# A change to a kernel

A Trainium2 kernel in raw Bass. Each change is traced through the code before it is run; then its result is given, and at the end why.

## The inputs

From the reference program:

~~~python
kernel_name = 'mk_gnn_resnorm_d2_gnn_r8_96c75d'
~~~

The reference program's inputs, by name, type and shape:

~~~text
x: float32 [12500, 64]
src: int32 [412500]
dst: int32 [412500]
edge_attr_2: float32 [412500, 2]
edge_attr_64: float32 [412500, 64]
L1_gnn_flux_Wh: float32 [3, 64, 64]
L1_gnn_flux_bh: float32 [3, 64]
L1_gnn_flux_Wo: float32 [64, 128]
L1_gnn_flux_bo: float32 [128]
L1_gnn_flux_ln_w: float32 [128]
L1_gnn_flux_ln_b: float32 [128]
L1_gnn_a_Wh: float32 [3, 64, 64]
L1_gnn_a_bh: float32 [3, 64]
L1_gnn_a_Wo: float32 [64, 64]
L1_gnn_a_bo: float32 [64]
L1_gnn_a_ln_w: float32 [64]
L1_gnn_a_ln_b: float32 [64]
~~~

## The kernel

This version passes the check below. Parts that the changes do not touch are left out, as marked.

~~~python
from contextlib import ExitStack, contextmanager
import concourse.bass as bass
import concourse.mybir as mybir
F32 = mybir.dt.float32
BF16 = mybir.dt.bfloat16
I32 = mybir.dt.int32
U8 = mybir.dt.uint8
FP8 = mybir.dt.float8e4
ALU = mybir.AluOpType
ACT = mybir.ActivationFunctionType
AX = mybir.AxisListType.X
P = 128
N = 12500
E = 412500
C = 64
K = 16
NB = 4
CH = -(-E // (P * K))
T = CH * K
EP = P * T
J = -(-N // P)
NP = P * J
# ... lines 23 to 29 stand in the diff
MANY = 4
PAIRS = J // 2
GN = 8
# ... lines 33 to 41 left out
N_LAST = N - (J - 1) * P
W4 = 2 * C + 2
ROW = 5 * C
JG = 14
NG = J // JG
GP = 8
PADP = max(p for p in range(1, P + 1) if 2 * (EP - E) % p == 0)
EPS = 1e-5
PAD_DST = 128 * P - 1
HE = 1024
TL = HE // P
HS = -(-E // HE)
SUB = HE // 2
SUBS = 2 * HS
ER = 4 * HE
RR = -(-E // ER)
# ... lines 58 to 67 left out
PARTS = GC // GB
BLKS = HQ * PARTS
RN = 4
# ... lines 71 to 77 stand in the diff
DONE = (HS - RB - (HS - RB) % RB - DONE_LAG * RB) // RB
DONE_PEEL = RB + (HS - RB) % RB + DONE_LAG * RB
HG = JG // 2
BLK2 = BLK + SLOTS + 8
J0 = 2 * DONE
JL = J - J0
assert 0 < DONE < PAIRS - 1 and JL > 1 and HS - RB > DONE_PEEL
CLEARS = 101
LONE_AT = (HS - 1) % RB
LONE_FIRST = LONE_AT + RB
LONES = (HS - LONE_FIRST + RB - 1) // RB
# ... lines 89 to 113 left out
def chunks(eng, body, total=CH, ring=NB, more=0):
# ... lines 115 to 132 left out
    def sem(name):
        held.append(nc.alloc_semaphore(name))
        return held[-1]
# ... lines 136 to 138 left out
class Chain:
    def __init__(self, eng, sem):
        self.eng, self.sem, self.base, self.n = eng, sem, 0, 0
    def link(self, ins):
        self.n += 1
        ins.then_inc(self.sem, 1)
        self.eng.wait_ge(self.sem, self.base + self.n)
    def at(self, base):
        self.base, self.n = base, 0
def build_program(nc, x, src, dst, nvec, fWh, fbh, fWo, fbo, flw, flb, aWh, abh, aWo, abo, alw, alb, out):
    scratch = lambda name, shape, dt=F32: nc.dram_tensor(name, shape, dt).ap()
    X = scratch("x_layer", (NP, C))
    XP = scratch("x_parts", (P, J * 3 * C), BF16)
    X1 = scratch("x_mid", (NP, C))
    S = scratch("running", (EP, C))
# ... lines 154 to 161 left out
    SRC2 = scratch("src_split", (EP, 2), BF16)
# ... lines 163 to 165 left out
    NEAR16 = scratch("near_ids", (RR * ER,), BF16)
# ... lines 167 to 171 left out
    with top:
        sb = lambda name, shape, dt=F32: top.enter_context(nc.sbuf_tensor(name, shape, dt))
# ... lines 174 to 186 left out
        picked = held.enter_context(nc.sbuf_tensor("picked", [P, PICKS, 2, SLOTS, 2], BF16))
        with ExitStack() as ctx:
# ... lines 189 to 195 left out
            src_in, dst_written = early_sem("early_src_in"), early_sem("early_dst_written")
# ... lines 197 to 200 left out
        with nc.If(general == 0):
            nc.all_engine_barrier()
            with semaphores(nc) as ahead_sem, nc.sbuf_tensor("edge_et", [P, RB, 4, TL], F32) as et:
                et_in = [ahead_sem(f"edge_et_in{b}") for b in range(2)]
                with ExitStack() as ctx:
                    x_parts = [ctx.enter_context(nc.sbuf_tensor(f"x_parts{i}", [P, J, 3 * C], BF16)) for i in range(2)]
# ... lines 207 to 243 left out
def prepare(nc, src, dst, DST, wide_src, dst_f, src_in, dst_written, ident, eps_col, ones, node_ramp, rises, row_key):
    with semaphores(nc) as sem_, ExitStack() as ctx:
        sem = lambda name: sem_(f"prep_{name}")
        sb = lambda name, shape, dt=F32: ctx.enter_context(nc.sbuf_tensor(f"prep_{name}", shape, dt))
        dst_i = sb("dst_i", [P, T], I32)
        firsts = sb("firsts", [P, NBLK])
        rise = sb("rise", [P, P])
        rises_ps = ctx.enter_context(nc.psum_tensor("rises_ps", [P, NBLK], F32))
        padded, src_padded, loaded, consts, order, pool_order = (
            sem(n) for n in ("padded", "src_padded", "loaded", "consts", "order", "pool_order"))
        firsts_ready, rises_seen, tables = (sem(n) for n in ("firsts_ready", "rises_seen", "tables"))
        mid = slice(NEAR, NEAR + T)
        block = ctx.enter_context(nc.Block())
        def bring_in(eng, own, e, signal, padded, count):
# ... lines 258 to 264 stand in the diff
            bring_in(sp, dst_i, dst, loaded, padded, 1)
            sp.wait_ge(tables, 1)
            sp.dma_start(DST[0:EP].rearrange("(p t) -> p t", p=P), dst_f).then_inc(dst_written, 16)
# ... lines 268 to 274 stand in the diff
                act.dma_start(wide_src[r.start + 1:r.stop + 1, 0:NEAR], rows[r, :]).then_inc(src_in, 16)
        @block.gpsimd
        def _(pool):
            o = Chain(pool, pool_order)
            o.link(pool.memset(rise[:, :], 0.0))
            o.link(pool.affine_select(out=rise[:, :], in_=rise[:, :], compare_op=ALU.not_equal, fill=1.0,
                                      base=0, pattern=[[-1, P]], channel_multiplier=1))
            pool.affine_select(out=rise[:, :], in_=rise[:, :], compare_op=ALU.not_equal, fill=-1.0,
                               base=1, pattern=[[-1, P]], channel_multiplier=1).then_inc(consts, 1)
# ... lines 284 to 291 left out
            pool.affine_select(out=ident[:, :], in_=ident[:, :], compare_op=ALU.not_equal, fill=1.0,
                               base=0, pattern=[[-1, P]], channel_multiplier=1).then_inc(consts, 1)
# ... lines 294 to 299 left out
        def _(dve):
            o = Chain(dve, order)
# ... lines 302 to 308 stand in the diff
            dve.memset(rises[:, NBLK:NBLK + 1], 1.0)
            for g in range(NG):
                dve.tensor_scalar(row_key[:, g:g + 1], dst_f[:, 0:1], -float(g * JG * P), None, ALU.add).then_inc(order, 1)
            o.n += NG
            dve.wait_ge(order, o.n)
            o.link(dve.memset(row_key[0:1, :], -float(NP)))
            dve.wait_ge(rises_seen, 1)
            o.link(dve.tensor_copy(rises[:, 0:NBLK], rises_ps[:, :]))
def prepare_general(nc, src, dst, nvec, NV, B, src_sb, keep, ident, ones, first_dst, lead_idx, goes_on, passes, ends_here):
    with semaphores(nc) as sem_, ExitStack() as ctx:
        sem = lambda name: sem_(f"all_{name}")
        sb = lambda name, shape, dt=F32: ctx.enter_context(nc.sbuf_tensor(f"all_{name}", shape, dt))
# ... lines 321 to 329 left out
        cleared, zeroed, loaded, listed, order, diag_ready, rows_seen, nv_done, b_zero = (
            sem(n) for n in ("cleared", "zeroed", "loaded", "listed", "order", "diag_ready", "rows_seen", "nv_done", "b_zero"))
        block = ctx.enter_context(nc.Block())
        @block.sync
        def _(sp):
            sp.wait_ge(cleared, 2)
            for own, e in ((dst_i[:, :], dst), (src_sb[:, :], src)):
                sp.dma_start(own[0:P - 1, :], e[0:(P - 1) * T].rearrange("(p t) -> p t", p=P - 1)).then_inc(loaded, 16)
                sp.dma_start(own[P - 1:P, 0:E_LAST], e[(P - 1) * T:E].rearrange("(p t) -> p t", p=1)).then_inc(loaded, 16)
# ... lines 339 to 351 left out
        def _(pool):
            pool.memset(zeros[:, :], 0.0).then_inc(zeroed, 1)
            pool.iota(part_row[:, :], pattern=[[1, 1]], base=0, channel_multiplier=T,
                      allow_small_or_imprecise_dtypes=True).then_inc(listed, 1)
# ... lines 356 to 360 left out
        def _(dve):
            o = Chain(dve, order)
            dve.memset(dst_i[:, :], PAD_DST).then_inc(cleared, 1)
# ... lines 364 to 368 left out
            dve.wait_ge(loaded, 64)
            o.link(dve.tensor_copy(dst_f[:, :], dst_i[:, :]))
            dve.tensor_scalar(diag[:, 0:P], ident[:, :], dst_f[:, 0:1], None, ALU.mult).then_inc(diag_ready, 1)
            dve.tensor_scalar(diag[:, P:2 * P], ident[:, :], dst_f[:, T - 1:T], None, ALU.mult).then_inc(diag_ready, 1)
# ... lines 373 to 376 left out
            dve.wait_ge(listed, 1)
# ... lines 378 to 386 left out
def find_nodes(nc, x, src, dst, nvec, XP, DST, SRC2, ET, NEAR16, BASE, BASE_F, work_buf, nv_buf, wide_src, src_in, dst_written,
               src_f, node_ramp, rises, row_key, ident, ones, cnt, has, rcnt, end_idx, start_idx, beyond, src_at, near_at, slot_at, picked):
    with semaphores(nc) as sem_, ExitStack() as ctx:
        sem = lambda name: sem_(f"find_{name}")
        sb = lambda name, shape, dt=F32: ctx.enter_context(nc.sbuf_tensor(f"find_{name}", shape, dt))
        node_id, start, at = sb("node_id", [P, J]), sb("start", [P, J + 1]), sb("at", [P, PAIRS])
# ... lines 393 to 397 left out
        hit = [sb(f"hit{i}", [P, HG, n]) for i, n in enumerate((BLK, BLK2))]
# ... lines 399 to 404 left out
        first_at, span_gap, past = sb("first_at", [1, 2 * HQ], I32), sb("span_gap", [1, 2 * HQ]), sb("past", [P, 1])
        tile_low = sb("tile_low", [P, 2 * HQ])
# ... lines 407 to 419 stand in the diff
        split, low, mid = same2[:, :].rearrange("p (t c) -> p t c", c=2), src_f[:, NEAR:NEAR + T].bitcast(I32), slice(NEAR, NEAR + T)
        end_ps, any_ps = (ctx.enter_context(nc.psum_tensor(n, [P, J], F32)) for n in ("end_ps", "any_ps"))
        banks = [ctx.enter_context(nc.psum_tensor(f"bank{i}", [P, 512], F32)) for i in range(6)]
        edge_ps = [b[:, 0:4 * RR].rearrange("p (t r) -> p t r", t=4) for b in banks[2:4]]
# ... lines 424 to 438 stand in the diff
        lanes_ready, placed = sem("lanes_ready"), sem("placed")
# ... lines 440 to 445 stand in the diff
            o = Chain(pool, pool_order)
            pool.iota(node_id[:, :], pattern=[[P, J]], base=0, channel_multiplier=1,
                      allow_small_or_imprecise_dtypes=True).then_inc(consts, 1)
            pool.iota(even_id[:, :], pattern=[[2 * P, PAIRS]], base=0, channel_multiplier=2,
                      allow_small_or_imprecise_dtypes=True).then_inc(consts, 1)
            pool.iota(odd_id[:, :], pattern=[[2 * P, PAIRS]], base=1, channel_multiplier=2,
                      allow_small_or_imprecise_dtypes=True).then_inc(consts, 1)
            pool.iota(done_by[:, :], pattern=[[RB * HE, DONE]], base=(DONE_PEEL - STORE_LAG) * HE, channel_multiplier=0,
# ... lines 454 to 458 left out
            pool.affine_select(out=down[:, :], in_=down[:, :], compare_op=ALU.not_equal, fill=1.0,
                               base=-1, pattern=[[-1, P]], channel_multiplier=1).then_inc(consts, 1)
            pool.memset(wrap[0:1, P - 1:P], 1.0).then_inc(consts, 1)
            o.link(pool.memset(place_of[:, :, :, :], 0.0))
            for k in range(2):
                for i in range(2):
                    pool.affine_select(out=place_of[:, k, i, :], in_=place_of[:, k, i, :], compare_op=ALU.not_equal, fill=1.0,
                                       base=k * P - i, pattern=[[1, P]], channel_multiplier=-2).then_inc(consts, 1)
            pool.wait_ge(dst_written, 32)
            for g in range(NG):
                pool.wait_ge(found, g + 1)
# ... lines 470 to 475 stand in the diff
                for i in range(2):
# ... lines 477 to 482 stand in the diff
            pe.wait_ge(consts, 11)
            for g in range(NG):
# ... lines 485 to 491 left out
            for k in range(NG):
                pe.wait_ge(lanes_ready, k + 1)
                for half in range(2):
                    for i in range(2):
                        mm = pe.matmul(start_ps[:, half, :], place_of[:, half, i, :], lane_start[:, i, k * HG:(k + 1) * HG],
                                       start=(i == 0), stop=(i == 1))
# ... lines 498 to 504 stand in the diff
                    turn = 8 * k + g
                    if turn >= 2:
                        pe.wait_ge(e_taken, turn - 1)
                    for t in range(4):
                        cols = slice((4 * u + t) * P, (4 * u + t + 1) * P)
                        of = e_src_f[:, cols] if f == 0 else e_near[:, cols] if f == 1 else e_nv[:, k % 2, cols, f - 2]
                        mm = pe.transpose(edge_ps[turn % 2][:, t, :], of, ident[0:RR, 0:RR])
                    mm.then_inc(e_turned, 1)
# ... lines 513 to 516 left out
            pe.matmul(any_ps[:, 0:1], ones[:, :], big[:, :], start=True, stop=True).then_inc(told, 1)
        @block.scalar
        def _(act):
# ... lines 520 to 526 stand in the diff
                    act.dma_start(to[0:96, :], rows[0:96, cols]).then_inc(e_in[b], 16)
                    act.dma_start(to[96:RR - 1, :], rows[96:RR - 1, cols]).then_inc(e_in[b], 16)
                    if over(k):
                        act.dma_start(to[RR - 1:RR, 0:over(k)], e[(RR - 1) * ER + k * HE:(RR - 1) * ER + k * HE + over(k)]
                                      .rearrange("(r t) -> r t", r=1)).then_inc(e_in[b], 16)
                rows = nvec[0:(RR - 1) * ER, :].rearrange("(r t) d -> r t d", t=ER)
                act.dma_start(e_nv[0:96, b, :, :], rows[0:96, cols, :]).then_inc(e_in[b], 16)
                act.dma_start(e_nv[96:RR - 1, b, :, :], rows[96:RR - 1, cols, :]).then_inc(e_in[b], 16)
                if over(k):
                    act.dma_start(e_nv[RR - 1:RR, b, 0:over(k), :], nvec[(RR - 1) * ER + k * HE:(RR - 1) * ER + k * HE + over(k), :]
                                  .rearrange("(r t) d -> r t d", r=1)).then_inc(e_in[b], 16)
            act.wait_ge(after_clear, 1)
# ... lines 539 to 548 stand in the diff
                    f, u = g // 2, g % 2
                    turn = 8 * k + g
                    act.wait_ge(e_turned, turn + 1)
                    to = work[:, b, :, f * TL + 4 * u:f * TL + 4 * u + 4]
                    if f == 0:
                        to = to.bitcast(I32)
                    act.activation(to, edge_ps[turn % 2][:, :, :].rearrange("p t r -> p r t"), ACT.Copy).then_inc(e_taken, 1)
                act.wait_ge(e_taken, 8 * k + 8)
# ... lines 557 to 565 stand in the diff
            act.wait_ge(e_based, 32)
            act.wait_ge(e_near_out, 16 * 8)
            act.wait_ge(e_stored, 16 * 4)
# ... lines 569 to 593 stand in the diff
            sp.wait_ge(spans, 1)
            for t in range(2 * HQ):
                at_edge = sp.value_load(first_at[0:1, t:t + 1], min_val=0, max_val=E - SPAN)
# ... lines 597 to 599 left out
        def _(dve):
            o = Chain(dve, order)
            dve.wait_ge(consts, 11)
# ... lines 603 to 623 stand in the diff
                o.link(dve.tensor_scalar(low, wide_src[:, mid], 7, None, ALU.logical_shift_right))
                o.link(dve.tensor_copy(split[:, :, 1], low))
# ... lines 626 to 657 stand in the diff
                if d == 1:
                    dve.wait_ge(src_out, 16)
                into = same_sum if d == 1 else same
                o.link(dve.tensor_tensor(into, src_f[:, NEAR:NEAR + T], src_f[:, NEAR - d:NEAR - d + T], ALU.is_equal))
                if d > 1:
                    o.link(dve.tensor_tensor(same_sum, same_sum, same, ALU.add))
            def gaps():
                dve.wait_ge(e_after, 32)
                oe.link(dve.tensor_tensor(gap[:, 0:7], base[:, 1:8], base[:, 0:7], ALU.subtract))
# ... lines 667 to 671 left out
                dve.sem_inc(e_tables, 1)
# ... lines 673 to 675 left out
            for g in range(NG):
# ... lines 677 to 680 left out
                for b, tiles in enumerate(in_bank):
                    own, n = slice(tiles[0], tiles[-1] + 1), len(tiles)
                    lanes = slice(g * HG + tiles[0], g * HG + tiles[-1] + 1)
                    o.link(dve.tensor_tensor(less[:, own, :], rows_of(g, b)[:, :, 0:NBLK], even_id[:, lanes].unsqueeze(2).broadcast_to([P, n, NBLK]), ALU.is_lt))
                    o.link(dve.tensor_scalar(at[:, lanes], rows_of(g, b)[:, :, NBLK], -1.0, float(T), ALU.add, ALU.mult))
                dve.sem_inc(row_used, 1)
                o.link(dve.tensor_reduce(t[:, js], less[:, :, :], AX, ALU.add))
# ... lines 688 to 695 stand in the diff
                dve.wait_ge(fetched[g], 16 * HG)
                for i, (ids, n) in enumerate(((even_id, BLK), (odd_id, BLK2))):
                    o.link(dve.tensor_tensor(hit[i][:, :, :], near[:, lanes, 0:n], ids[:, lanes].unsqueeze(2).broadcast_to([P, HG, n]), ALU.is_lt))
                    o.link(dve.tensor_reduce(t[:, lanes], hit[i][:, :, :], AX, ALU.add))
# ... lines 700 to 702 left out
                o.link(dve.tensor_copy(start[:, js].rearrange("p (m k) -> p k m", k=2), start_ps))
                o.link(dve.tensor_copy(slot_at[:, js], start[:, js]))
                if g == 1:
# ... lines 706 to 718 stand in the diff
            o.link(dve.tensor_scalar(span_high, ids, 7, None, ALU.logical_shift_right))
            o.link(dve.tensor_scalar(span_base, ids, float(J), None, ALU.mult))
            o.link(dve.scalar_tensor_tensor(ids, span_high, -float(P * J - 1), span_base, ALU.mult, ALU.add))
            o.link(dve.tensor_copy(span_base, span_dst))
            o.link(dve.tensor_tensor(near_at[:, :, :].rearrange("p k (i c) -> p k i c", i=2),
                                     span_base.rearrange("p (k i c) -> p k i c", i=2, c=GC),
                                     tile_low[:, :].rearrange("p (k i) -> p k i", i=2).unsqueeze(3).broadcast_to([P, HQ, 2, GC]), ALU.subtract))
# ... lines 726 to 741 left out
            dve.tensor_tensor(big[:, :], big[:, :], most[:, :], ALU.add).then_inc(asked, 1)
# ... lines 743 to 755 left out
def gather_rows(pool, XP, src_at, rows, used, fetched, before, ahead=None):
# ... lines 757 to 768 left out
def first_layer(nc, SRC2, A, XP, XP2, parts, rcnt, cnt, ident, src_at, near_at, slot_at, picked, values, win):
    now, new = parts
    with semaphores(nc) as sem_, ExitStack() as ctx:
        sem = lambda name: sem_(f"one_{name}")
        sb = lambda name, shape, dt=F32: ctx.enter_context(nc.sbuf_tensor(f"one_{name}", shape, dt))
        value = sb("value", [P, 2 * J])
        slot = sb("slot", [P, 2, 2, P], BF16)
        slot_id, mask, high_base = sb("slot_id", [P, SLOTS]), sb("mask", [P, 2, SLOTS], BF16), sb("high_base", [P, 1])
# ... lines 777 to 780 left out
        xp = sb("xp", [P, 2, 3, C], BF16)
        rows = sb("rows", [P, 2, 2 * GB, 3 * C], BF16)
# ... lines 783 to 789 left out
        listed, hot_ready, counted, taken, issued, storing = (
            sem(n) for n in ("listed", "hot_ready", "counted", "taken", "issued", "storing"))
        summed, made, order, values_set = (sem(n) for n in ("summed", "made", "order", "values_set"))
        sel_ready, used, edge_made, edge_order, tabled = (sem(n) for n in ("sel_ready", "used", "edge_made", "edge_order", "tabled"))
        x_in = [sem(f"x_in{g}") for g in range(NG)]
# ... lines 795 to 797 left out
        def _(pool):
            pool.iota(value[:, :], pattern=[[1, 2 * J]], base=0, channel_multiplier=0,
                      allow_small_or_imprecise_dtypes=True).then_inc(listed, 1)
            pool.iota(slot_id[:, :], pattern=[[1, SLOTS]], base=0, channel_multiplier=0,
                      allow_small_or_imprecise_dtypes=True).then_inc(listed, 1)
# ... lines 803 to 841 left out
        def _(dve):
            o = Chain(dve, order)
            oe = Chain(dve, edge_order)
            om = Chain(dve, mask_order)
            dve.wait_ge(listed, 2)
# ... lines 847 to 867 left out
            def trim(h):
                om.at(h.c)
                own = picked[:, h.place % PICKS, :, :, 0]
# ... lines 871 to 874 left out
                dve.scalar_tensor_tensor(own, own, 1.0, mask[:, :, :], ALU.add, ALU.mult).then_inc(masked, 1)
# ... lines 876 to 901 left out
        def _(pe):
# ... lines 903 to 915 left out
            def step(h, more=True):
                for s in range(QUADS):
# ... lines 918 to 931 left out
                    if s == 2:
                        if early(h, 2):
                            for g in range(NG):
                                pe.wait_ge(x_in[g], 16)
# ... lines 936 to 953 left out
        def _(act):
            for g in range(NG):
                cols = slice(g * JG * 3 * C, (g + 1) * JG * 3 * C)
                act.dma_start(now[:, g * JG:(g + 1) * JG, :].rearrange("p j c -> p (j c)"), XP[:, cols]).then_inc(x_in[g], 16)
            def list_slots(h):
# ... lines 959 to 963 left out
                act.activation(slot[:, h.b, 1, :], turned_ps[:, 1, :], ACT.Identity, bias=high_base[:, 0:1]).then_inc(slots_ready, 1)
            def step(h, more=True):
# ... lines 966 to 968 left out
                for s in range(QUADS):
# ... lines 970 to 972 left out
                    act.activation(to, count[s % 2][:, :, 0:4 * J].rearrange("p b (n v) -> p v b n", n=2),
                                   ACT.Copy, saturate=True).then_inc(taken, 1)
# ... lines 975 to 993 left out
        i, at = (m * 2 * GB + e) // GC, (m * 2 * GB + e) % GC
# ... lines 995 to 997 left out
def split3(o, dve, whole, parts, rest):
    o.link(dve.tensor_copy(parts[0], whole))
    o.link(dve.tensor_tensor(rest, whole, parts[0], ALU.subtract))
    o.link(dve.tensor_copy(parts[1], rest))
    o.link(dve.tensor_tensor(rest, rest, parts[1], ALU.subtract))
    o.link(dve.tensor_copy(parts[2], rest))
# ... lines 1004 to 1010 left out
        self.at = 2 * (h.fifth - 1) if edge else 2 * h.c + 2 * HQ
# ... lines 1012 to 1020 left out
def later_layers(nc, A, XP2, XP3, parts, rcnt, src_at, near_at, values, win, x, T5, X1, Y3, eps_col, ident,
                 fWh, fbh, fWo, fbo, flw, flb, aWh, alw, alb, ET, et, et_in):
    with semaphores(nc) as sem_, ExitStack() as ctx:
        sem = lambda name: sem_(f"two_{name}")
        sb = lambda name, shape, dt=F32: ctx.enter_context(nc.sbuf_tensor(f"two_{name}", shape, dt))
        xw, rest = sb("xw", [P, 2, C]), sb("rest", [P, 2, C])
        xp = sb("xp", [P, 2, 3, C], BF16)
        rows = sb("rows", [P, PARTS, 2 * GB, 3 * C], BF16)
# ... lines 1029 to 1054 left out
        cleared, loaded, setup = sem("cleared"), sem("loaded"), sem("setup")
        names = "squares rooted normed turned x_ready h_ready m_ready y_ready y_done o_ready o_used sq_ready var2 std_ready row_done y3_done"
        sems = {k: sem(k) for k in names.split()}
        row_stored = [sem(f"row_stored{b}") for b in range(RN)]
        x_in = [sem(f"x_in{b}") for b in range(RN)]
# ... lines 1060 to 1067 left out
        def _(act):
            def set_up():
                act.wait_ge(cleared, 3)
                for half in range(2):
                    r = slice(C * half, C * half + C)
                    for i in range(3):
                        act.dma_start(W[r, i, r], fWh[i, :, :]).then_inc(loaded, 16)
                        act.dma_start(bh[r, i:i + 1], fbh[i, :].rearrange("(c o) -> c o", o=1)).then_inc(loaded, 16)
                    act.dma_start(WY[r, r], aWh[0, :, :]).then_inc(loaded, 16)
                    act.dma_start(wo[r, :], fWo).then_inc(loaded, 16)
                for t, a in ((bo, fbo), (flw_b, flw), (flb_b, flb), (alw_b, alw), (alb_b, alb)):
                    act.dma_start(t[:, :], a.partition_broadcast(P)).then_inc(loaded, 16)
# ... lines 1080 to 1091 left out
            def flux_root(n):
                act.wait_ge(sems["var2"], n + 1)
                act.activation(ssq[:, :], ssq[:, :], ACT.Sqrt, bias=eps_col[:, 0:1], scale=1.0 / (2 * C)).then_inc(sems["std_ready"], 1)
            def node(it, final=False):
# ... lines 1096 to 1098 left out
                act.activation(stat[:, :], stat[:, :], ACT.Sqrt, bias=eps_col[:, 0:1], scale=1.0 / C).then_inc(sems["rooted"], 1)
# ... lines 1100 to 1104 left out
                act.activation(xT[:, :], tp, ACT.Copy).then_inc(sems["x_ready"], 1)
# ... lines 1106 to 1118 left out
        def _(sp):
            def load(h, layer):
                b = (h.b2 + layer) % 2
                if not layer and early(h, 2):
                    return
                sp.wait_ge(summed, layer * DP + h.c - 1)
                sp.dma_start(win[:, b, :, :, :].rearrange("p h j n -> p (h j n)"), A[bass.ds(pair_of(h, layer) * P, P), :]).then_inc(brought[b], 16)
# ... lines 1126 to 1163 left out
        def _(pe):
# ... lines 1165 to 1169 left out
            def first(it):
# ... lines 1171 to 1187 left out
            def step(h, layer, ending=False):
# ... lines 1189 to 1201 left out
                for at in range(2 * J):
                    half, j = at // J, at % J
# ... lines 1204 to 1222 left out
        def _(dve):
            o = Chain(dve, order)
            oe = Chain(dve, edge_order)
# ... lines 1226 to 1271 left out
            base = oi.n
# ... lines 1273 to 1276 left out
            def flux_in(m, slot, turn, full):
# ... lines 1278 to 1285 left out
                part = [y3[:, slot, :, i, :] for i in range(3)]
# ... lines 1287 to 1310 left out
            def norm(it, sums, done, final=False):
                if not final:
                    oi.at(base + it.n * LINKS - (LINKS - FIRST_LINKS) if from_item(it, 1) else base)
                own = xn[:, it.slot, :, :]
# ... lines 1315 to 1363 left out
def bring(nc, X, x3):
    with semaphores(nc) as sem, nc.Block() as block:
        loaded = sem("x3_loaded")
# ... lines 1367 to 1372 left out
        sem = lambda name: sem_(f"{tag}_{name}")
        sb = lambda name, shape, dt=F32: ctx.enter_context(nc.sbuf_tensor(f"{tag}_{name}", shape, dt))
        rows = sb("rows", [P, NB, K, C])
# ... lines 1376 to 1436 left out
    sem = lambda name: sem_(f"{tag}_m_{name}")
    sb = lambda name, shape, dt=F32: ctx.enter_context(nc.sbuf_tensor(f"{tag}_m_{name}", shape, dt))
# ... lines 1439 to 1466 left out
        pool.indirect_dma_start(S, bass.IndirectOffsetOnAxis(ap=lead_idx[:, 0:1], axis=0), carried[:, 0:width], None,
                                compute_op=ALU.add).then_inc(mended, 16)
# ... lines 1469 to 1472 left out
        sem = lambda name: sem_(f"{tag}_{name}")
        sb = lambda name, shape, dt=F32: ctx.enter_context(nc.sbuf_tensor(f"{tag}_{name}", shape, dt))
# ... lines 1475 to 1533 left out
def edge_pass(nc, src, LONE, T5, X1, Y3, ET, et, et_in, NEAR16, BASE, BASE_F, ACC, ident, eps_col, aWh, abh, aWo, abo, cnt, alw, alb, out):
# ... lines 1535 to 1537 left out
    with semaphores(nc) as sem_, ExitStack() as ctx:
        sem = lambda name: sem_(f"edge_{name}")
        sb = lambda name, shape, dt=F32: ctx.enter_context(nc.sbuf_tensor(f"edge_{name}", shape, dt))
        ps = lambda name, shape: ctx.enter_context(nc.psum_tensor(f"edge_{name}", shape, F32))
        rows = sb("rows", [P, RB, TL, W5])
# ... lines 1543 to 1574 left out
        node_sums, own = sb("node_sums", [P, 2, SC]), sb("own", [P, 2, W5])
# ... lines 1576 to 1584 left out
        sums_ps, part, kept = ps("sums_ps", [P, 512]), ps("part", [P, TL, C]), ps("kept", [P, 512])
# ... lines 1586 to 1616 left out
        def store(eng, h, u, at=None):
# ... lines 1618 to 1627 left out
        def _(sp):
            L = sems["loaded"]
            sp.dma_start(base_i[:, :], BASE.rearrange("(o s) -> o s", o=1)[:, 0:SUBS + 2]).then_inc(sems["base_in"], 16)
            first = src[LONE_FIRST * HE:(LONE_FIRST + (LONES - 1) * RB) * HE].rearrange("(k t) -> k t", t=RB * HE)[:, 0:P]
# ... lines 1632 to 1653 left out
            bases = []
# ... lines 1655 to 1925 left out
        def _(dve):
# ... lines 1927 to 1950 left out
            dve.wait_ge(sems["loaded"], n_loaded)
# ... lines 1952 to 1971 left out
            base = o.n
# ... lines 1973 to 2086 left out
            oe = Chain(dve, sems["order_e"])
# ... lines 2088 to 2106 left out
def node_mlps(nc, x, x3, X1, T4, B, start_idx, eps_col, ident, fWh, fbh, fWo, fbo, flw, flb, aWh, alw, alb):
    PAD_J = -(-J // GP) * GP
    NGP = PAD_J // GP
    with semaphores(nc) as sem_, ExitStack() as ctx:
        sem = lambda name: sem_(f"mlp_{name}")
        sb = lambda name, shape, dt=F32: ctx.enter_context(nc.sbuf_tensor(f"mlp_{name}", shape, dt))
        ps = lambda name, shape: ctx.enter_context(nc.psum_tensor(f"mlp_{name}", shape, F32))
# ... lines 2114 to 2141 left out
        real = [min(GP, J - g * GP) for g in range(NGP)]
        @block.sync
        def _(sp):
            L = sems["loaded"]
# ... lines 2146 to 2178 left out
            dve.wait_ge(sems["loaded"], n_loaded)
# ... lines 2180 to 2291 left out
def flux_pass(nc, T4, B, NV, S4, src_sb, keep, first_dst, run_end, ident, eps_col, aWh, abh, aWo, abo):
    Q = K // 2
    H = K * C // 512
    with semaphores(nc) as sem_, ExitStack() as ctx:
        sem = lambda name: sem_(f"flux_{name}")
        sb = lambda name, shape, dt=F32: ctx.enter_context(nc.sbuf_tensor(f"flux_{name}", shape, dt))
        ps = lambda name, shape: ctx.enter_context(nc.psum_tensor(f"flux_{name}", shape, F32))
        rows = sb("rows", [P, NB, K, ROW])
# ... lines 2300 to 2339 left out
            L = sems["loaded"]
# ... lines 2341 to 2471 left out
        def _(dve):
# ... lines 2473 to 2478 left out
            dve.wait_ge(sems["loaded"], n_loaded)
# ... lines 2480 to 2488 left out
            base = o.n
# ... lines 2490 to 2512 left out
            def combine(h):
# ... lines 2514 to 2539 left out
                first = run[:, h.b2, :, 0]
# ... lines 2541 to 2554 left out
def final(nc, S4, T4, X1, out, run_end, carried, ident, goes_on, passes, ends_here, lead_idx, end_idx,
          has, cnt, eps_col, alw, alb):
    with semaphores(nc) as sem_, ExitStack() as ctx:
        sem = lambda name: sem_(f"fin_{name}")
        sb = lambda name, shape, dt=F32: ctx.enter_context(nc.sbuf_tensor(f"fin_{name}", shape, dt))
        sums = sb("sums", [P, 2, JG, W4])
        own = sb("own", [P, 2, JG, 2 * C])
# ... lines 2562 to 2567 left out
        mended, order, loaded, squares, rooted, used, done, stored = (
# ... lines 2569 to 2653 left out
~~~

## The check

Each version is built for the chip and then run in the instruction-level simulator with its race detector on. The run must end, and the outputs must be finite and agree with the reference within bounds. A version can fail by a data race, a semaphore race, a deadlock, NaN or inf, wrong values, a read of memory that it has not written, or a refusal by the build. The simulator fills memory that was never written with NaN and refuses most reads of bytes that still belong to an earlier tile.

## Change 1, to the kernel above

~~~diff
--- before.py
+++ after.py
@@ -23,7 +23,9 @@
 SLOTS = 64
 BLK = 32
 NBLK = T // BLK
-NEAR = 7
+NEAR = 5
+XR = 4
+STRETCH = 101
 PICKS = 5
 PICKED = 3
 TB = 512 // (NBLK + 1)
@@ -71,7 +73,7 @@
 X_Y, X_F0, X_N, X_F1, X_W, X_B = 0, C, 2 * C, 2 * C + 2, 3 * C + 2, 4 * C + 2
 S_W, S_U, S_N = 0, C, 2 * C
 assert SUBS + 2 <= RR * ER // SUB and RR < P and RR > 96 and NP >= N + NW
-assert J % JG == 0 and CH > NB and P == 128 and J < P and T % BLK == 0 and 2 * SLOTS == P and JG % 2 == 0
+assert J % JG == 0 and CH > NB and P == 128 and J < P and T % BLK == 0 and T % STRETCH == 0 and STRETCH >= SLOTS and 2 * SLOTS == P and JG % 2 == 0
 assert GC % GB == 0 and BLKS == DP - 1 and DP % 2 == 1 and BLKS % 2 == 0 and PARTS == 5
 DONE_LAG = 3
 STORE_LAG = 12
@@ -258,7 +260,8 @@
             rows = e[0:(P - 1) * T].rearrange("(p t) -> p t", p=P - 1)
             eng.dma_start(own[0:96, :], rows[0:96, :]).then_inc(signal, 16)
             eng.wait_ge(padded, count)
-            eng.dma_start(own[96:P - 1, :], rows[96:P - 1, :]).then_inc(signal, 16)
+            eng.dma_start(own[96:112, :], rows[96:112, :]).then_inc(signal, 16)
+            eng.dma_start(own[112:P - 1, :], rows[112:P - 1, :]).then_inc(signal, 16)
             eng.dma_start(own[P - 1:P, 0:E_LAST], e[(P - 1) * T:E].rearrange("(p t) -> p t", p=1)).then_inc(signal, 16)
         @block.sync
         def _(sp):
@@ -268,7 +271,7 @@
             sp.dma_start(DST[EP:EP + BLK2].rearrange("(p t) -> p t", p=1), dst_f[P - 1:P, E_LAST:E_LAST + BLK2]).then_inc(dst_written, 16)
         @block.scalar
         def _(act):
-            act.wait_ge(loaded, 48)
+            act.wait_ge(loaded, 64)
             bring_in(act, wide_src[:, mid], src, src_in, src_padded, 2)
             rows = src[0:(P - 1) * T].rearrange("(p t) -> p t", p=P - 1)[:, T - NEAR:T]
             for r in (slice(0, 112), slice(112, P - 1)):
@@ -302,7 +305,7 @@
             dve.memset(dst_i[96:P, E_LAST:T], PAD_DST).then_inc(padded, 1)
             dve.memset(wide_src[0:1, 0:NEAR], -1).then_inc(src_padded, 1)
             dve.memset(eps_col[:, :], EPS)
-            dve.wait_ge(loaded, 48)
+            dve.wait_ge(loaded, 64)
             dve.tensor_copy(dst_f, dst_i[:, :]).then_inc(tables, 1)
             dve.wait_ge(tables, 1)
             dve.tensor_copy(firsts[:, :], dst_f.rearrange("p (b e) -> p b e", e=BLK)[:, :, 0]).then_inc(firsts_ready, 1)
@@ -407,13 +410,14 @@
         done_by, late = sb("done_by", [1, DONE]), flat[0:1, 4 * 2 * HQ * GC:4 * 2 * HQ * GC + DONE]
         e_dst, e_src = sb("e_dst", [RR, 2, HE], I32), sb("e_src", [RR, 2, HE], I32)
         e_nv = nv_buf[0:RR, :].rearrange("r (b e d) -> r b e d", b=2, d=2)
-        e_dst_f, e_src_f, e_near, e_near16 = sb("e_dst_f", [RR, HE]), sb("e_src_f", [RR, HE]), sb("e_near", [RR, HE]), sb("e_near16", [RR, HE], BF16)
+        e_src_f, e_near, e_near16 = sb("e_src_f", [RR, HE]), sb("e_near", [RR, HE]), sb("e_near16", [RR, HE], BF16)
+        base_below = sb("base_below", [RR, 8])
         base, base_i, after, gap = sb("base", [RR, 8]), sb("base_i", [RR, 8], I32), sb("after", [RR, 2], I32), sb("gap", [RR, 8])
         wide = sb("wide", [P, 1])
-        hits, most, t, u, end = sb("hits", [P, NBLK]), sb("most", [P, 1]), sb("t", [P, J]), sb("u", [P, J]), sb("end", [P, J])
+        hits, most, t, u, end = sb("hits", [P, T // STRETCH]), sb("most", [P, 1]), sb("t", [P, J]), sb("u", [P, J]), sb("end", [P, J])
         big = sb("big", [P, 1])
         real = sb("real", [P, 1])
-        x0 = sb("x0", [P, 2, JG, C])
+        x0 = sb("x0", [P, XR, JG, C])
         xp = sb("xp", [P, 2, JG, 3 * C], BF16)
         same2 = sb("same2", [P, 2 * T], BF16)
         same, same_sum = same2[:, 0:T], same2[:, T:2 * T]
@@ -424,15 +428,16 @@
         start_ps = banks[5][:, 0:JG].rearrange("p (k m) -> p k m", k=2)
         in_bank = [range(k, min(k + TB, HG)) for k in range(0, HG, TB)]
         rows_of = lambda g, b: banks[g % 2 * 3 + b][:, 0:TB * (NBLK + 1)].rearrange("p (j c) -> p j c", j=TB)[:, 0:len(in_bank[b]), :]
-        e_order, e_clear, e_ready, e_turned, e_taken, e_stored, e_near_out, e_based, e_tables, e_after, after_clear = (
-            sem(n) for n in ("e_order", "e_clear", "e_ready", "e_turned", "e_taken", "e_stored", "e_near_out", "e_based",
+        e_order, e_clear, e_turned, e_taken, e_stored, e_near_out, e_based, e_tables, e_after, after_clear = (
+            sem(n) for n in ("e_order", "e_clear", "e_turned", "e_taken", "e_stored", "e_near_out", "e_based",
                              "e_tables", "e_after", "after_clear"))
         e_in = [sem(f"e_in{b}") for b in range(2)]
         consts, order, pool_order, starts, ends, asked, told, slots_in, slots_listed = (
             sem(n) for n in ("consts", "order", "pool_order", "starts", "ends", "asked", "told", "slots_in", "slots_listed"))
-        x_in, x_out = ([sem(f"{n}{b}") for b in range(2)] for n in ("x_in", "x_out"))
+        x_in, x_out = [sem(f"x_in{b}") for b in range(XR)], [sem(f"x_out{b}") for b in range(2)]
+        x_cast, x_less, x_masked, based, near_cast = (sem(n) for n in ("x_cast", "x_less", "x_masked", "based", "near_cast"))
         spans, spans_in = sem("spans"), sem("spans_in")
-        x_clear, x_split = sem("x_clear"), sem("x_split")
+        x_clear = sem("x_clear")
         flagged, row_seen, row_used = (sem(n) for n in ("flagged", "row_seen", "row_used"))
         found = sem("found")
         src_split, src_out = sem("src_split"), sem("src_out")
@@ -440,6 +445,8 @@
         fetched = [sem(f"fetched{g}") for g in range(NG)]
         block = ctx.enter_context(nc.Block())
         over = lambda k: max(0, min(HE, E_ROW - k * HE))
+        x_order = [(g, i) for first in range(0, NG, 2) for i in range(3) for g in range(first, min(first + 2, NG))]
+        x_step = lambda g, i: 1 + [at for at in x_order if i == 2 or at[1] < 2].index((g, i))
         n_edges = lambda k: sum(16 * 3 * (3 if over(i) else 2) for i in range(k % 2, k + 1, 2))
         @block.gpsimd
         def _(pool):
@@ -470,6 +477,12 @@
                 for j in range(g * HG, (g + 1) * HG):
                     pool.indirect_dma_start(near[:, j, :], None, DST.rearrange("(e o) -> e o", o=1),
                                             bass.IndirectOffsetOnAxis(ap=near_idx[:, j:j + 1], axis=0)).then_inc(fetched[g], 16)
+            def clear(k):
+                pool.wait_ge(e_turned, 8 * k + 8)
+                pool.memset(e_dst[96:RR, k, :], PAD_DST).then_inc(e_clear, 1)
+                pool.memset(e_src[96:RR, k, :], 0).then_inc(e_clear, 1)
+                pool.memset(e_nv[96:RR, k, :, :], 0.0).then_inc(e_clear, 1)
+            clear(0)
             pool.wait_ge(slots_listed, 1)
             pool.wait_ge(src_out, 16)
             for q in range(PICKED):
@@ -477,6 +490,7 @@
                     j = 2 * (HQ + q) + i
                     pool.indirect_dma_start(picked[:, q, i, :, :].rearrange("p s c -> p (s c)"), None, SRC2,
                                             bass.IndirectOffsetOnAxis(ap=slot_at[:, j:j + 1], axis=0)).then_inc(slots_in, 16)
+            clear(1)
             pool.wait_ge(slots_in, 16 * 2 * PICKED)
         @block.tensor
         def _(pe):
@@ -498,7 +512,7 @@
                 mm.then_inc(placed, 1)
                 if k >= 4:
                     continue
-                pe.wait_ge(e_ready, k + 1)
+                pe.wait_ge(near_cast, 5 * (k + 1))
                 pe.wait_ge(e_in[k % 2], n_edges(k))
                 for g in range(8):
                     f, u = g // 2, g % 2
@@ -520,7 +534,7 @@
             def load(k):
                 b = k % 2
                 if k >= 2:
-                    act.wait_ge(e_clear, k - 1)
+                    act.wait_ge(e_clear, 3 * (k - 1))
                 cols = slice(k * HE, (k + 1) * HE)
                 for to, e in ((e_dst[:, b, :], dst), (e_src[:, b, :], src)):
                     rows = e[0:(RR - 1) * ER].rearrange("(r t) -> r t", t=ER)
@@ -539,10 +553,40 @@
             act.dma_start(after[0:RR - 2, :], dst[ER:(RR - 1) * ER].rearrange("(r t) -> r t", t=ER)[:, 0:2]).then_inc(e_after, 16)
             act.dma_start(after[RR - 2:RR - 1, :], dst[(RR - 1) * ER:(RR - 1) * ER + 2].rearrange("(r t) -> r t", t=2)).then_inc(e_after, 16)
             act.wait_ge(dst_written, 32)
+            def edges(k):
+                b = k % 2
+                act.wait_ge(e_in[b], n_edges(k))
+                act.wait_ge(based, k + 1)
+                if k:
+                    act.wait_ge(e_turned, 8 * k)
+                    act.wait_ge(e_near_out, 32 * k)
+                for u in range(2):
+                    half, below = slice(u * SUB, (u + 1) * SUB), base_below[:, 2 * k + u:2 * k + u + 1]
+                    act.activation(e_near[:, half], e_dst[:, b, half], ACT.Identity, bias=below).then_inc(near_cast, 1)
+                    act.activation(e_near16[:, half], e_dst[:, b, half], ACT.Identity, bias=below).then_inc(near_cast, 1)
+                act.activation(e_src_f[:, :], e_src[:, b, :], ACT.Copy).then_inc(near_cast, 1)
+            def split_x():
+                part = lambda g, i: xp[:, g % 2, :, i * C:(i + 1) * C]
+                for first in range(0, NG, 2):
+                    for i in range(3):
+                        for g in range(first, min(first + 2, NG)):
+                            if i == 0:
+                                act.wait_ge(x_in[g % XR], 16 * (g // XR + 1 + (g == NG - 1)))
+                                if g == NG - 1:
+                                    act.wait_ge(x_masked, 1)
+                                if g >= 2:
+                                    act.wait_ge(x_out[g % 2], 16 * (g // 2))
+                            else:
+                                act.wait_ge(x_less, x_step(g, i - 1))
+                            act.activation(part(g, i), x0[:, g % XR, :, :], ACT.Copy).then_inc(x_cast, 1)
             for k in range(2):
                 load(k)
+            edges(0)
+            split_x()
             for k in range(4):
                 b = k % 2
+                if k:
+                    edges(k)
                 if k >= 2:
                     act.wait_ge(e_stored, 16 * (k - 1))
                 for g in range(8):
@@ -557,9 +601,10 @@
                 act.dma_start(ET[:, k, :], work[:, b, :, :].rearrange("p r f -> p (r f)")).then_inc(e_stored, 16)
                 if k < 2:
                     load(k + 2)
-                edges = NEAR16.rearrange("(r t) -> r t", t=ER)[:, k * HE:(k + 1) * HE]
+                listed = NEAR16.rearrange("(r t) -> r t", t=ER)[:, k * HE:(k + 1) * HE]
+                act.wait_ge(near_cast, 5 * (k + 1))
                 for r in (slice(0, 96), slice(96, RR)):
-                    act.dma_start(edges[r, :], e_near16[r, :]).then_inc(e_near_out, 16)
+                    act.dma_start(listed[r, :], e_near16[r, :]).then_inc(e_near_out, 16)
             act.wait_ge(e_tables, 1)
             act.dma_start(BASE.rearrange("(r s) -> r s", r=RR), base_i[:, :]).then_inc(e_based, 16)
             act.dma_start(BASE_F.rearrange("(r s) -> r s", r=RR), base[:, :]).then_inc(e_based, 16)
@@ -569,25 +614,25 @@
         @block.sync
         def _(sp):
             def load(g):
-                if g >= 2:
-                    sp.wait_ge(x_split, g - 1)
+                if g >= XR:
+                    sp.wait_ge(x_cast, x_step(g - XR, 2))
                 elif g == 0:
                     sp.wait_ge(x_clear, 1)
                 whole = min(JG, J - 1 - g * JG)
-                sp.dma_start(x0[:, g % 2, 0:whole, :],
-                             x[g * JG * P:(g * JG + whole) * P, :].rearrange("(j p) c -> p j c", p=P)).then_inc(x_in[g % 2], 16)
+                sp.dma_start(x0[:, g % XR, 0:whole, :],
+                             x[g * JG * P:(g * JG + whole) * P, :].rearrange("(j p) c -> p j c", p=P)).then_inc(x_in[g % XR], 16)
                 if whole < JG:
-                    sp.dma_start(x0[0:N_LAST, g % 2, JG - 1, :], x[(J - 1) * P:N, :]).then_inc(x_in[g % 2], 16)
-            for g in range(NG + 1):
-                if g < NG:
-                    load(g)
-                if g == 1:
-                    sp.wait_ge(src_split, 2)
-                    sp.dma_start(SRC2.rearrange("(p t) c -> p (t c)", p=P), split.rearrange("p t c -> p (t c)")).then_inc(src_out, 16)
-                if g:
-                    sp.wait_ge(x_split, g)
-                    sp.dma_start(XP[:, (g - 1) * JG * 3 * C:g * JG * 3 * C],
-                                 xp[:, (g - 1) % 2, :, :].rearrange("p j c -> p (j c)")).then_inc(x_out[(g - 1) % 2], 16)
+                    sp.dma_start(x0[0:N_LAST, g % XR, JG - 1, :], x[(J - 1) * P:N, :]).then_inc(x_in[g % XR], 16)
+            for g in range(XR):
+                load(g)
+            sp.wait_ge(src_split, 2)
+            sp.dma_start(SRC2.rearrange("(p t) c -> p (t c)", p=P), split.rearrange("p t c -> p (t c)")).then_inc(src_out, 16)
+            for g in range(NG):
+                sp.wait_ge(x_cast, x_step(g, 2))
+                sp.dma_start(XP[:, g * JG * 3 * C:(g + 1) * JG * 3 * C],
+                             xp[:, g % 2, :, :].rearrange("p j c -> p (j c)")).then_inc(x_out[g % 2], 16)
+                if g + XR < NG:
+                    load(g + XR)
             for b in range(2):
                 sp.wait_ge(x_out[b], 16 * len(range(b, NG, 2)))
             sp.wait_ge(src_out, 16)
@@ -603,21 +648,23 @@
             o.link(dve.memset(start[:, J:J + 1], float(E)))
             dve.memset(after[:, :], N - 1).then_inc(after_clear, 1)
             dve.memset(wide[:, :], 0.0)
-            dve.memset(x0[:, (NG - 1) % 2, :, :], 0.0).then_inc(x_clear, 1)
+            dve.memset(x0[:, (NG - 1) % XR, :, :], 0.0).then_inc(x_clear, 1)
             o.link(dve.tensor_scalar(real[:, :], node_id[:, J - 1:J], float(N), None, ALU.is_lt))
             def split_x():
-                for g in range(NG):
-                    b = g % 2
-                    n_in = g // 2 + 1 + (g == NG - 1)
-                    dve.wait_ge(x_in[b], 16 * n_in)
-                    if g >= 2:
-                        dve.wait_ge(x_out[b], 16 * (g // 2))
-                    if g == NG - 1:
-                        o.link(dve.tensor_scalar(x0[:, b, JG - 1, :], x0[:, b, JG - 1, :], real[:, 0:1], None, ALU.mult))
-                    split3(o, dve, x0[:, b, :, :], [xp[:, b, :, i * C:(i + 1) * C] for i in range(3)], x0[:, b, :, :])
-                    dve.sem_inc(x_split, 1)
+                def mask():
+                    g = NG - 1
+                    dve.wait_ge(x_in[g % XR], 16 * (g // XR + 2))
+                    dve.tensor_scalar(x0[:, g % XR, JG - 1, :], x0[:, g % XR, JG - 1, :], real[:, 0:1], None, ALU.mult).then_inc(x_masked, 1)
+                for first in range(0, NG, 2):
+                    if first == NG - 1:
+                        mask()
+                    for i in range(2):
+                        for g in range(first, min(first + 2, NG)):
+                            dve.wait_ge(x_cast, x_step(g, i))
+                            own = x0[:, g % XR, :, :]
+                            dve.tensor_tensor(own, own, xp[:, g % 2, :, i * C:(i + 1) * C], ALU.subtract).then_inc(x_less, 1)
             def split_src():
-                dve.wait_ge(src_in, 16 * 5)
+                dve.wait_ge(src_in, 16 * 6)
                 o.link(dve.tensor_scalar(low, wide_src[:, mid], P - 1, None, ALU.bitwise_and))
                 o.link(dve.tensor_copy(split[:, :, 0], low))
                 dve.sem_inc(src_split, 1)
@@ -626,32 +673,17 @@
                 dve.sem_inc(src_split, 1)
                 o.link(dve.tensor_copy(src_f[:, :], wide_src))
             oe = Chain(dve, e_order)
-            def edges(k):
-                b = k % 2
+            def bases(k):
+                b, at = k % 2, slice(2 * k, 2 * k + 2)
                 dve.wait_ge(e_in[b], n_edges(k))
-                if k:
-                    dve.wait_ge(e_turned, 8 * k)
-                    dve.wait_ge(e_near_out, 32 * k)
-                oe.link(dve.tensor_copy(e_dst_f[:, :], e_dst[:, b, :]))
-                at = base[:, 2 * k:2 * k + 2]
-                oe.link(dve.tensor_scalar(at, e_dst_f[:, :].rearrange("r (s e) -> r s e", e=SUB)[:, :, 0], float(N - 1), None, ALU.min))
+                first = e_dst[:, b, :].rearrange("r (s e) -> r s e", e=SUB)[:, :, 0]
+                oe.link(dve.tensor_scalar(base[:, at], first, float(N - 1), None, ALU.min))
                 if k == 0:
                     oe.link(dve.memset(base[0:1, 0:1], 0.0))
-                oe.link(dve.tensor_tensor(e_near[:, :].rearrange("r (s e) -> r s e", e=SUB), e_dst_f[:, :].rearrange("r (s e) -> r s e", e=SUB),
-                                          at.unsqueeze(2).broadcast_to([RR, 2, SUB]), ALU.subtract))
-                oe.link(dve.tensor_copy(e_near16[:, :], e_near[:, :]))
-                oe.link(dve.tensor_copy(e_src_f[:, :], e_src[:, b, :]))
-                dve.sem_inc(e_ready, 1)
-            def clear(k):
-                b = k % 2
-                if k < 2:
-                    dve.wait_ge(e_turned, 8 * k + 8)
-                    dve.memset(e_dst[96:RR, b, :], PAD_DST)
-                    dve.memset(e_src[96:RR, b, :], 0)
-                    dve.memset(e_nv[96:RR, b, :, :], 0.0).then_inc(e_clear, 1)
+                dve.tensor_scalar(base_below[:, at], base[:, at], -1.0, None, ALU.mult).then_inc(based, 1)
             def alike(d):
                 if d > NEAR:
-                    o.link(dve.tensor_reduce(hits[:, :], same_sum.rearrange("p (b e) -> p b e", e=BLK), AX, ALU.add))
+                    o.link(dve.tensor_reduce(hits[:, :], same_sum.rearrange("p (b e) -> p b e", e=STRETCH), AX, ALU.add))
                     o.link(dve.tensor_reduce(most[:, :], hits[:, :], AX, ALU.max))
                     o.link(dve.tensor_scalar(most[:, :], most[:, :], float(MANY), None, ALU.is_ge))
                     return
@@ -688,8 +720,8 @@
                 o.link(dve.tensor_scalar(t[:, js], t[:, js], -1.0, 0.0, ALU.add, ALU.max))
                 o.link(dve.scalar_tensor_tensor(at[:, js], t[:, js], float(BLK), at[:, js], ALU.mult, ALU.add))
                 dve.tensor_copy(near_idx[:, js], at[:, js]).then_inc(found, 1)
-                if g == 2:
-                    split_src()
+            bases(0)
+            split_src()
             split_x()
             for g in range(NG):
                 js, lanes = slice(g * JG, (g + 1) * JG), slice(g * HG, (g + 1) * HG)
@@ -706,13 +738,13 @@
                     dve.sem_inc(slots_listed, 1)
                     o.link(dve.tensor_scalar(first_at[:, :], start[0:1, 0:2 * HQ], float(E - SPAN), None, ALU.min))
                     dve.sem_inc(spans, 1)
-                if g < 4:
-                    edges(g)
-                    alike(2 * g + 1)
-                    clear(g)
-                    alike(2 * g + 2)
-                elif g == 4:
+                if g < 3:
+                    bases(g + 1)
+                if g == 3:
                     gaps()
+                if g < NEAR:
+                    alike(g + 1)
+            alike(NEAR + 1)
             dve.sem_inc(starts, 1)
             dve.wait_ge(spans_in, 16 * 4 * HQ)
             ids = src_at[:, :, :].rearrange("p t c -> p (t c)")
~~~

### Trace

1. The diff, hunk by hunk.
 - Constants: `NEAR` 7→5, `XR = 4`, `STRETCH = 101`, and a new assert.
 - Preparation: the partition 96 to 126 load is cut in two, so `loaded` waits become 64 and the `src_in` wait becomes 16*6.
 - Buffers: `e_dst_f` goes, `base_below` [101,8] comes, `hits` becomes [P,32], `x0` gets 4 slots.
 - Semaphores: `e_ready` and `x_split` go. `x_cast`, `x_less`, `x_masked`, `based`, `near_cast` and four `x_in` come. `x_order` and `x_step` compute counts.
 - Pool: takes over `clear(0)` and `clear(1)`, with three `e_clear` increments each.
 - PE: waits on `near_cast`.
 - ACT: gains `edges(k)` and `split_x`.
 - SP: four loads ahead, then SRC2, then the stores.
 - DVE: gets `bases`, `mask`, a subtract loop, and `alike` spread over g.

2. Shapes. CH = ceil(412500/2048) = 202, T = 3232, NBLK = 101, J = 98, NG = 7, HG = 7, RR = 101. T/STRETCH = 32 exactly, matching `hits`. SBUF growth per partition is 7168 for `x0` plus 32 for `base_below`, less 4096 for `e_dst_f` and 276 for `hits`, about 2.8 KB. The total cannot be formed from the printed lines.

3. Do the preparation counts agree? `bring_in` now issues 4 DMAs, so `loaded` reaches 64. On ACT it adds 4 to `src_in`, and the two row-slice DMAs add 2, giving 96 = 16*6. The row ranges 0:96, 96:112, 112:127 and 127 cover all partitions once. These counts hold.

4. Can the clears deadlock? `clear(0)` waits `e_turned` 8. PE reaches those turns after `lanes_ready` 1 and `near_cast` 5. ACT's `edges(0)` needs `e_in[0]` at n_edges(0) = 144 and `based` 1, and DVE issues `bases(0)` before its fetch loop. DVE's g = 1 signals `slots_listed` before `bases(2)`, which needs 288 on `e_in[0]`. That is ACT's `load(2)`, behind `e_clear` 3, which is what `clear(0)` gives. `bases(3)` needs 144+96 = 240 on `e_in[1]` from `load(3)`, behind `e_clear` 6 from `clear(1)`. Pool gets there once the picks are issued, and their waits, `slots_listed` and `src_out`, do not depend on g = 2. No cycle appears.

5. Is `e_dst` cleared while still read? `e_turned` 8 on PE follows `near_cast` 5, so ACT's five reads are complete. `near_cast` follows `based` 1, so DVE's read of `first` is complete too. The PE reads of `e_nv` are the turned transposes themselves. The clear is ordered on every reader.

6. Are the ACT edge outputs overwritten early? `edges(1)` waits `e_turned` 8 for `e_near` and `e_src_f`, and `e_near_out` 32 for `e_near16`. The DMA of `e_near16` waits `near_cast` 5*(k+1). The bias column is an fp32 per-partition SBUF operand, which the Trainium skill's ScalarE page on activation LUTs allows. The value dst - base is the former subtraction, small integers in fp32. This holds.

7. Now the x split. `x_order` is (0,0),(1,0),(0,1),(1,1),(0,2),(1,2),(2,0),(3,0),(2,1),(3,1),(2,2),(3,2),(4,0)... and ends (6,0),(6,1),(6,2). ACT does `act.activation(part(g, i), x0[:, g % XR, :, :], ACT.Copy).then_inc(x_cast, 1)` for all three i, so `x_cast` counts 21 events. DVE increments `x_less` only for i = 0 and 1, 14 events. `x_step` filters out i = 2 unless its own i is 2. So `x_step(g, 2)` counts in `x_cast` units, and `x_step(g, 0 or 1)` counts in `x_less` units.

8. Who uses which unit? ACT's `act.wait_ge(x_less, x_step(g, i - 1))` is consistent: (0,0)→1, (1,0)→2, (0,1)→3, (1,1)→4, (2,0)→5. SP's `x_step(g, 2)` on `x_cast` is consistent: g=0→5, g=1→6, g=2→11. DVE's line is `dve.wait_ge(x_cast, x_step(g, i))` with i in 0, 1. That is an `x_less` number applied to `x_cast`.

9. First trip, first = 0: waits 1, 2, 3, 4 on `x_cast`, and the true positions are 1, 2, 3, 4. No error shows, because no i = 2 event precedes them.

10. Middle trip, first = 2: (2,0) has filtered index 4, so the wait is `x_cast` >= 5. Its true position is 7. Value 5 is reached when ACT finishes (0,2). ACT then still has (1,2), and before (2,0) it must pass `x_in[2]` 16 and `x_out[0]` 16, the completed store of group 0. DVE waits on neither.

11. What does DVE touch then? `own = x0[:, 2, :, :]` is read and written, and `xp[:, 0, :, 0:C]` is read, which still holds group 0's high part. ACT's (2,0) reads `x0[:, 2]` and writes `xp[:, 0, :, 0:C]`. Does anything else order the pair? The preceding DVE instruction is (1,1), gated by `x_cast` 4. No other wait stands between it and (2,0). ACT's (2,0) has no `x_less` wait, since i = 0. The engines are independent processors, as the Trainium skill's architecture page says. So the two accesses are unordered, and DVE's write to `x0[:, 2]` is not even ordered with the load DMA behind `x_in[2]`.

12. Later trips widen the gap: (4,0) waits 9 where 13 is right, and (6,0) waits 13 where 19 is right. At g = 6, `mask()` at least waits `x_in[2]` 48, which matches one load of g = 2 plus two of g = 6. On the likely schedule DVE also subtracts the wrong group's part, so XP would be wrong too. The counts are too low, never too high, so this does not hang.

13. Remaining places. `x_clear` zeroes slot 6 % 4 = 2 before SP's first load. `load(g + 4)` waits `x_cast` at `x_step(g, 2)`, the last proper read of that slot. SRC2 waits `src_split` 2, issued before DVE's `split_x`. `alike` now takes d = 1 to 5 at g = 0 to 4 and reduces after the loop, and `same_sum` tops out at 5, exact in BF16.

14. Weighing. One defect stands: the DVE wait on `x_cast` uses a count for the other semaphore from group 2 on. It leaves DVE's read-modify-write of `x0[:, 2]` and its read of `xp[:, 0]` unordered with ACT's copy and with the load. The race detector should meet that before any output is compared, so a data race is forecast, with wrong values as its later consequence.

Verdict before the run: it fails with a data race (chance of passing: 3 in 100).

### Result

The version failed with a data race.

~~~text
RaceCondition: Single-core race (core 0)
READ(find_x0) without proper synchronization with prior op WRITE(find_x0) that updates find_x_in2 to 16, but this READ only waited on find_x_in2 >= 0. The prior op is SDMA packets on HWDGE queue of SP (qSPDynamicHW) engines 0,1,2,3,4,5,6,7,8,9,10,11,12,13,14,15 (#8 on engine 0).
Prior Instruction I-853 :  SP DMACopy out=[dt.float32@find_x0_set+1792:[[3584, 128], [64, 14], [1, 64]]] in=[dt.float32@in_x_set+229376:[[64, 128], [8192, 14], [1, 64]]] queue=qSPDynamicHW mode=Copy oob_is_err=True cce_op=AluOpType.bypass single_packet=False ant_dge_precooked=True  update:S[find_x_in2]+=16
Current Instruction I-1254 : DVE TensorTensor wait:S[find_x_cast]>=5 out=[dt.float32@find_x0_set+1792:[[3584, 128], [1, 896]]] in=[dt.float32@find_x0_set+1792:[[3584, 128], [1, 896]], dt.bfloat16@find_xp_set:[[5376, 128], [192, 14], [1, 64]]] op=AluOpType.subtract  update:S[find_x_less]++1
~~~

## Trying a fix

Steps 8 to 11 found this: I-1254 is DVE's subtract for (2,0), waiting `x_cast` >= 5, an `x_less` index. I-853 is the load of group 2, offset 1792 = 2 * 896. The wait must give the position in the whole `x_order`, 7.

~~~diff
--- before.py
+++ after.py
@@ -661,5 +661,5 @@
                     for i in range(2):
                         for g in range(first, min(first + 2, NG)):
-                            dve.wait_ge(x_cast, x_step(g, i))
+                            dve.wait_ge(x_cast, 1 + x_order.index((g, i)))
                             own = x0[:, g % XR, :, :]
                             dve.tensor_tensor(own, own, xp[:, g % 2, :, i * C:(i + 1) * C], ALU.subtract).then_inc(x_less, 1)
~~~

Group 2 now waits for 7, group 4 for 13 and group 6 for 19, each the very copy whose part is subtracted; that copy follows `x_in` and `x_out`. ACT's later copies need only earlier subtracts, so the higher counts close no cycle. The other `x_step` uses already count their own semaphore. The remaining risk is a later fault in the moved edge work or in left-out lines, which the early stop hid. Chance of passing: 82 in 100.

The patched version passed the check.

The run confirms the recount: with 7, 13 and 19 on `x_cast` the check passes, though the patched version was not run on a chip. The patch cures the fault and keeps the split over ACT and DVE; DVE gives up only the unsafe early start. No other `x_step` wait needs mending.

Two phrases need correcting. "must give": 7 is the least safe count, and 8 would also do. "need only earlier subtracts": copy (6,0) also waits `x_masked`, and part 0 waits `x_in` and, from group 2, `x_out`.

## Why change 1 failed

The deciding rule comes from the code: DVE borrows ACT's ordering only if its count lies past ACT's own wait. Before the change DVE itself waited on `x_in` and `x_out`.

A chip could give wrong values. By the Trainium skill's DMA page, only the full 16 means that the data has landed. DVE could subtract from unloaded rows, using group 0's part still in `xp` (not run).

The trace in hindsight. The forecast of the trace was right. Steps 8 to 11 decided it: they separated the two counts and named both the load behind `x_in[2]` and ACT's copy as unordered. The message confirms the load. The ACT pair and the wrong values of step 12 were not reported (not run).

The edge counts 144, 288 and 240 of step 4 rest on `E_ROW`, whose line is left out. The patched version keeps the moved clears, the `near_cast` counts, the 64 and 96 waits and the buffers, so the check met no fault in them; it tested none of them alone.

To carry over. When one helper computes wait counts for two semaphores that advance at different rates, recount each wait against the semaphore it names, beyond the first trip. Here the first pair of groups agrees and the error starts at group 2.
